# Deeper staging ring and an in-flight limit for the embedding-row gathers on the GpSimd queue

A Trainium2 kernel in raw Bass, reviewed for correctness before it was run.

## The reference

~~~python
import numpy as np
import jax
import jax.numpy as jnp
def _softmax(x, axis=-1):
    return jax.nn.softmax(x, axis=axis)
def _gelu(x):
    return jax.nn.gelu(x, approximate=True)
def _silu(x):
    return jax.nn.silu(x)
def _sigmoid(x):
    return jax.nn.sigmoid(x)
def _layernorm(x, axis=-1, eps=1e-05):
    m = jnp.mean(x, axis=axis, keepdims=True)
    v = jnp.var(x, axis=axis, keepdims=True)
    return (x - m) / jnp.sqrt(v + eps)
def _scatter_add(tgt, idx, src, axis=0):
    return tgt.at[idx].add(src)
def _segment_sum(src, seg, n):
    return jax.ops.segment_sum(src, seg, n)
kernel_name = 'mk_dlrm_tower_d1_rec_r8_ffe6a9'
def setup_inputs(seed: int=0):
    np.random.seed(seed)
    _w = jnp.asarray
    def _rec_inputs():
        import jax
        import jax.numpy as jnp
        _tk = jax.random.key(seed)
        dense_ctx = jax.random.normal(jax.random.fold_in(_tk, 190), (1024, 16), jnp.float32)
        ids = jnp.stack([jax.random.randint(jax.random.fold_in(_tk, 200 + f), (1024,), 0, v, jnp.int32) for f, v in enumerate([1250, 1250, 1000, 125000, 12500, 12500, 1250, 125000, 125000, 1000, 1000, 12500, 12500, 12500, 1000, 1000, 1000, 1000, 1250, 1000, 1000, 1250, 1250, 1000, 1000, 12500, 12500, 1000, 1250, 12500, 1000, 1250])], axis=1)
        tbl_0 = 0.05 * jax.random.normal(jax.random.fold_in(_tk, 500 + 0), (1250, 64), jnp.float32)
        tbl_1 = 0.05 * jax.random.normal(jax.random.fold_in(_tk, 500 + 1), (1250, 64), jnp.float32)
        tbl_2 = 0.05 * jax.random.normal(jax.random.fold_in(_tk, 500 + 2), (1000, 64), jnp.float32)
        tbl_3 = 0.05 * jax.random.normal(jax.random.fold_in(_tk, 500 + 3), (125000, 64), jnp.float32)
        tbl_4 = 0.05 * jax.random.normal(jax.random.fold_in(_tk, 500 + 4), (12500, 64), jnp.float32)
        tbl_5 = 0.05 * jax.random.normal(jax.random.fold_in(_tk, 500 + 5), (12500, 64), jnp.float32)
        tbl_6 = 0.05 * jax.random.normal(jax.random.fold_in(_tk, 500 + 6), (1250, 64), jnp.float32)
        tbl_7 = 0.05 * jax.random.normal(jax.random.fold_in(_tk, 500 + 7), (125000, 64), jnp.float32)
        tbl_8 = 0.05 * jax.random.normal(jax.random.fold_in(_tk, 500 + 8), (125000, 64), jnp.float32)
        tbl_9 = 0.05 * jax.random.normal(jax.random.fold_in(_tk, 500 + 9), (1000, 64), jnp.float32)
        tbl_10 = 0.05 * jax.random.normal(jax.random.fold_in(_tk, 500 + 10), (1000, 64), jnp.float32)
        tbl_11 = 0.05 * jax.random.normal(jax.random.fold_in(_tk, 500 + 11), (12500, 64), jnp.float32)
        tbl_12 = 0.05 * jax.random.normal(jax.random.fold_in(_tk, 500 + 12), (12500, 64), jnp.float32)
        tbl_13 = 0.05 * jax.random.normal(jax.random.fold_in(_tk, 500 + 13), (12500, 64), jnp.float32)
        tbl_14 = 0.05 * jax.random.normal(jax.random.fold_in(_tk, 500 + 14), (1000, 64), jnp.float32)
        tbl_15 = 0.05 * jax.random.normal(jax.random.fold_in(_tk, 500 + 15), (1000, 64), jnp.float32)
        tbl_16 = 0.05 * jax.random.normal(jax.random.fold_in(_tk, 500 + 16), (1000, 64), jnp.float32)
        tbl_17 = 0.05 * jax.random.normal(jax.random.fold_in(_tk, 500 + 17), (1000, 64), jnp.float32)
        tbl_18 = 0.05 * jax.random.normal(jax.random.fold_in(_tk, 500 + 18), (1250, 64), jnp.float32)
        tbl_19 = 0.05 * jax.random.normal(jax.random.fold_in(_tk, 500 + 19), (1000, 64), jnp.float32)
        tbl_20 = 0.05 * jax.random.normal(jax.random.fold_in(_tk, 500 + 20), (1000, 64), jnp.float32)
        tbl_21 = 0.05 * jax.random.normal(jax.random.fold_in(_tk, 500 + 21), (1250, 64), jnp.float32)
        tbl_22 = 0.05 * jax.random.normal(jax.random.fold_in(_tk, 500 + 22), (1250, 64), jnp.float32)
        tbl_23 = 0.05 * jax.random.normal(jax.random.fold_in(_tk, 500 + 23), (1000, 64), jnp.float32)
        tbl_24 = 0.05 * jax.random.normal(jax.random.fold_in(_tk, 500 + 24), (1000, 64), jnp.float32)
        tbl_25 = 0.05 * jax.random.normal(jax.random.fold_in(_tk, 500 + 25), (12500, 64), jnp.float32)
        tbl_26 = 0.05 * jax.random.normal(jax.random.fold_in(_tk, 500 + 26), (12500, 64), jnp.float32)
        tbl_27 = 0.05 * jax.random.normal(jax.random.fold_in(_tk, 500 + 27), (1000, 64), jnp.float32)
        tbl_28 = 0.05 * jax.random.normal(jax.random.fold_in(_tk, 500 + 28), (1250, 64), jnp.float32)
        tbl_29 = 0.05 * jax.random.normal(jax.random.fold_in(_tk, 500 + 29), (12500, 64), jnp.float32)
        tbl_30 = 0.05 * jax.random.normal(jax.random.fold_in(_tk, 500 + 30), (1000, 64), jnp.float32)
        tbl_31 = 0.05 * jax.random.normal(jax.random.fold_in(_tk, 500 + 31), (1250, 64), jnp.float32)
        _rk = jax.random.fold_in(_tk, 7)
        W_top1 = 0.0441942 * jax.random.normal(jax.random.fold_in(_tk, 801), (512, 512), jnp.float32)
        W_top2 = 0.0441942 * jax.random.normal(jax.random.fold_in(_tk, 802), (512, 256), jnp.float32)
        W_top3 = 0.0625 * jax.random.normal(jax.random.fold_in(_tk, 803), (256, 1), jnp.float32)
        b_top1 = jnp.zeros((512,), jnp.float32)
        b_top2 = jnp.zeros((256,), jnp.float32)
        return (dense_ctx, ids, tbl_0, tbl_1, tbl_2, tbl_3, tbl_4, tbl_5, tbl_6, tbl_7, tbl_8, tbl_9, tbl_10, tbl_11, tbl_12, tbl_13, tbl_14, tbl_15, tbl_16, tbl_17, tbl_18, tbl_19, tbl_20, tbl_21, tbl_22, tbl_23, tbl_24, tbl_25, tbl_26, tbl_27, tbl_28, tbl_29, tbl_30, tbl_31, W_top1, b_top1, W_top2, b_top2, W_top3)
    dense_ctx, ids, tbl_0, tbl_1, tbl_2, tbl_3, tbl_4, tbl_5, tbl_6, tbl_7, tbl_8, tbl_9, tbl_10, tbl_11, tbl_12, tbl_13, tbl_14, tbl_15, tbl_16, tbl_17, tbl_18, tbl_19, tbl_20, tbl_21, tbl_22, tbl_23, tbl_24, tbl_25, tbl_26, tbl_27, tbl_28, tbl_29, tbl_30, tbl_31, W_top1, b_top1, W_top2, b_top2, W_top3 = _rec_inputs()
    def _L0_rec_setup():
        import jax, jax.numpy as jnp
        import numpy as np
        BATCH = 256
        NUM_FIELDS = 32
        EMBED = 64
        NPAIRS = NUM_FIELDS * (NUM_FIELDS - 1) // 2
        ROW, COL = np.triu_indices(NUM_FIELDS, k=1)
        ROW = jnp.asarray(ROW)
        COL = jnp.asarray(COL)
        key = jax.random.key(seed)
        k1, k2 = jax.random.split(key)
        emb_inputs = jax.random.normal(k1, (BATCH, NUM_FIELDS, EMBED), dtype=jnp.float32)
        fan_in = NPAIRS * EMBED
        fan_out = EMBED * EMBED
        std = float(np.sqrt(2.0 / (fan_in + fan_out)))
        kernel = jax.random.normal(k2, (EMBED, NPAIRS, EMBED), dtype=jnp.float32) * std
        return {'emb_inputs': emb_inputs, 'kernel': kernel}
    _L0_rec_all = _L0_rec_setup()
    _L0_rec_in = {k: v for k, v in _L0_rec_all.items() if k in ('kernel',)}
    del _L0_rec_all
    return {'dense_ctx': dense_ctx, 'ids': ids, 'tbl_0': tbl_0, 'tbl_1': tbl_1, 'tbl_2': tbl_2, 'tbl_3': tbl_3, 'tbl_4': tbl_4, 'tbl_5': tbl_5, 'tbl_6': tbl_6, 'tbl_7': tbl_7, 'tbl_8': tbl_8, 'tbl_9': tbl_9, 'tbl_10': tbl_10, 'tbl_11': tbl_11, 'tbl_12': tbl_12, 'tbl_13': tbl_13, 'tbl_14': tbl_14, 'tbl_15': tbl_15, 'tbl_16': tbl_16, 'tbl_17': tbl_17, 'tbl_18': tbl_18, 'tbl_19': tbl_19, 'tbl_20': tbl_20, 'tbl_21': tbl_21, 'tbl_22': tbl_22, 'tbl_23': tbl_23, 'tbl_24': tbl_24, 'tbl_25': tbl_25, 'tbl_26': tbl_26, 'tbl_27': tbl_27, 'tbl_28': tbl_28, 'tbl_29': tbl_29, 'tbl_30': tbl_30, 'tbl_31': tbl_31, 'W_top1': W_top1, 'b_top1': b_top1, 'W_top2': W_top2, 'b_top2': b_top2, 'W_top3': W_top3, 'L0_rec_kernel': _L0_rec_in['kernel']}
def reference(dense_ctx, ids, tbl_0, tbl_1, tbl_2, tbl_3, tbl_4, tbl_5, tbl_6, tbl_7, tbl_8, tbl_9, tbl_10, tbl_11, tbl_12, tbl_13, tbl_14, tbl_15, tbl_16, tbl_17, tbl_18, tbl_19, tbl_20, tbl_21, tbl_22, tbl_23, tbl_24, tbl_25, tbl_26, tbl_27, tbl_28, tbl_29, tbl_30, tbl_31, W_top1, b_top1, W_top2, b_top2, W_top3, L0_rec_kernel):
    import jax
    import jax.numpy as jnp
    def _L0_rec_ref(emb_inputs, kernel):
        import jax, jax.numpy as jnp
        import numpy as np
        BATCH = 256
        NUM_FIELDS = 32
        EMBED = 64
        NPAIRS = NUM_FIELDS * (NUM_FIELDS - 1) // 2
        ROW, COL = np.triu_indices(NUM_FIELDS, k=1)
        ROW = jnp.asarray(ROW)
        COL = jnp.asarray(COL)
        p = emb_inputs[:, ROW]
        q = emb_inputs[:, COL]
        kp = jnp.einsum('bpj,ipj->bpi', p, kernel)
        outputs = jnp.sum(kp * q, axis=-1)
        return outputs[:, None, :]
    e = jnp.stack([tbl_0[ids[:, 0]], tbl_1[ids[:, 1]], tbl_2[ids[:, 2]], tbl_3[ids[:, 3]], tbl_4[ids[:, 4]], tbl_5[ids[:, 5]], tbl_6[ids[:, 6]], tbl_7[ids[:, 7]], tbl_8[ids[:, 8]], tbl_9[ids[:, 9]], tbl_10[ids[:, 10]], tbl_11[ids[:, 11]], tbl_12[ids[:, 12]], tbl_13[ids[:, 13]], tbl_14[ids[:, 14]], tbl_15[ids[:, 15]], tbl_16[ids[:, 16]], tbl_17[ids[:, 17]], tbl_18[ids[:, 18]], tbl_19[ids[:, 19]], tbl_20[ids[:, 20]], tbl_21[ids[:, 21]], tbl_22[ids[:, 22]], tbl_23[ids[:, 23]], tbl_24[ids[:, 24]], tbl_25[ids[:, 25]], tbl_26[ids[:, 26]], tbl_27[ids[:, 27]], tbl_28[ids[:, 28]], tbl_29[ids[:, 29]], tbl_30[ids[:, 30]], tbl_31[ids[:, 31]]], axis=1)
    z = _L0_rec_ref(e, L0_rec_kernel)
    z = z.reshape(z.shape[0], -1)
    h = jnp.concatenate([z, dense_ctx], axis=1)
    h = jnp.maximum(h @ W_top1 + b_top1, 0.0)
    h = jnp.maximum(h @ W_top2 + b_top2, 0.0)
    y = h @ W_top3
    return y
_drawn_inputs = setup_inputs
def setup_inputs(seed=0):
    import zlib
    import numpy as np
    out = dict(_drawn_inputs(seed))
    spreads = {'b_top1': (0.0, 0.1), 'b_top2': (0.0, 0.1)}
    factors = {'tbl_0': 8.0,
     'tbl_1': 8.0,
     'tbl_2': 8.0,
     'tbl_3': 8.0,
     'tbl_4': 8.0,
     'tbl_5': 8.0,
     'tbl_6': 8.0,
     'tbl_7': 8.0,
     'tbl_8': 8.0,
     'tbl_9': 8.0,
     'tbl_10': 8.0,
     'tbl_11': 8.0,
     'tbl_12': 8.0,
     'tbl_13': 8.0,
     'tbl_14': 8.0,
     'tbl_15': 8.0,
     'tbl_16': 8.0,
     'tbl_17': 8.0,
     'tbl_18': 8.0,
     'tbl_19': 8.0,
     'tbl_20': 8.0,
     'tbl_21': 8.0,
     'tbl_22': 8.0,
     'tbl_23': 8.0,
     'tbl_24': 8.0,
     'tbl_25': 8.0,
     'tbl_26': 8.0,
     'tbl_27': 8.0,
     'tbl_28': 8.0,
     'tbl_29': 8.0,
     'tbl_30': 8.0,
     'tbl_31': 8.0,
     'L0_rec_kernel': 8.0}
    for name, (base, spread) in spreads.items():
        noise = np.random.default_rng([zlib.crc32(name.encode()), seed]).standard_normal(out[name].shape)
        drawn = base * np.exp(spread * noise) if base else spread * noise
        out[name] = jnp.asarray(drawn.astype(out[name].dtype))
    for name, factor in factors.items():
        out[name] = (out[name] * factor).astype(out[name].dtype)
    return out
~~~

## The kernel before

This version passed the check below.

~~~python
import numpy as np
import concourse.bass as bass
import concourse.mybir as mybir
F32 = mybir.dt.float32
I32 = mybir.dt.int32
ALU = mybir.AluOpType
ACT = mybir.ActivationFunctionType
BATCH, FIELDS, EMBED, DENSE = 1024, 32, 64, 16
HID1, HID2 = 512, 256
P = 128
HALVES = 2
ROWS = BATCH // HALVES
BLOCKS = BATCH // P
GROUPS = FIELDS // 2
FOURS = FIELDS // 4
TILES = FIELDS * (FIELDS - 1) // 4
SLOTS = TILES // 2
FC = (2 * TILES + DENSE) // P
CHUNK_TILES = P // 2
N1, N2 = HID1 // P, HID2 // P
K_LOAD = 8
K_AHEAD = 3
KP_RING = 3
PROD_RING = 12
LAG = 3
RAW_RING = 4
WIDTH = 256
STAGES = (1, 1, 1, 1)
LAST = len(STAGES) - 1
STAGES_PER_HALF = ROWS // WIDTH
BATCH_UNITS = (4, 4, 4, 4)
MIX0_ODD, GROUP_AT, MIX0_EVEN, MIX1_AT, MIX1_RING = 0, 1, 2 * GROUPS + 1, 2 * GROUPS + 2, 4
PLACES = MIX1_AT + MIX1_RING
def mixed_fields(m, i):
    if m % 2 == 0:
        return (4 * m, 4 * m + 3) if i == 0 else (4 * m + 1, 4 * m + 3)
    return (4 * m + 2, 4 * m + 1) if i == 0 else (4 * m + 2, 4 * m)
def slot_order():
    order = []
    for k in range(2, GROUPS):
        for a in range(2 * (k // 2)):
            order.append(((2 * a, (k, None)), (2 * a + 1, (k, None))))
        if k >= 5 and (k % 4 == 1 or k == GROUPS - 1):
            m = 2 * ((k - 5) // 4) if k < GROUPS - 1 else FOURS - 2
            order.append(((4 * m, (2 * m + 1, None)), (4 * m + 1, (0, m))))
            order.append(((4 * m + 4, (0, m + 1)), (4 * m + 5, (2 * m + 3, None))))
            if m % 4 == 2:
                order.append(((4 * m - 6, (1, m - 2)), (4 * m - 1, (1, m - 1))))
                order.append(((4 * m + 2, (1, m)), (4 * m + 7, (1, m + 1))))
    return order
SLOT = slot_order()
assert len(SLOT) == SLOTS
assert all(a[0] % 2 == 0 and b[0] % 2 == 1 for a, b in SLOT)
def partners(tile):
    factor, m = tile[1]
    return (2 * factor, 2 * factor + 1) if m is None else mixed_fields(m, factor)
TILE = [tile for slot in SLOT for tile in slot]
assert len({frozenset((tile[0], f)) for tile in TILE for f in partners(tile)}) == 2 * TILES
def group_place(st, k):
    return GROUP_AT + GROUPS * (st % 2) + k
def mixed_place(i, m):
    if i == 0:
        return MIX0_ODD if m % 2 else MIX0_EVEN
    return MIX1_AT + m % MIX1_RING
def factor_place(st, tile):
    factor, m = tile[1]
    return group_place(st, factor) if m is None else mixed_place(factor, m)
def groups_of(tile):
    owner, (factor, m) = tile
    return [owner // 2, factor] if m is None else [owner // 2, 2 * m, 2 * m + 1]
LOOKUP = (0, 1, 2)
SMALL, SMALL_C = 1000, 8
HOT_PAUSE = 4
HOT_UNITS = 2 * SMALL_C * WIDTH // (2 * ROWS)
WARM = 9
HOT_FIRST, HOT_LAST_AT = 3, 0
DENSE_AT = 24
UNIT_SLOTS = ROWS // WIDTH
UNIT = [(st, s) for st in range(len(STAGES)) for s in range(0, SLOTS, UNIT_SLOTS)]
UNITS = len(UNIT)
CHUNK_UNITS = CHUNK_TILES // (2 * UNIT_SLOTS)
def unit_slots(u):
    return range(UNIT[u][1], UNIT[u][1] + UNIT_SLOTS)
def unit_at(st, s):
    return (st * SLOTS + s) // UNIT_SLOTS
def batches():
    out = []
    for st in range(len(STAGES)):
        for c in range(0, SLOTS // UNIT_SLOTS, CHUNK_UNITS):
            first, end = c, min(c + CHUNK_UNITS, SLOTS // UNIT_SLOTS)
            for n in BATCH_UNITS:
                out.append((st, unit_at(st, 0) + first, min(n, end - first)))
                first += out[-1][2]
            assert first == end
    return out
BATCHES = batches()
BATCH_OF = [b for b, (st, u, n) in enumerate(BATCHES) for i in range(n)]
def batch_tiles(b):
    st, first, n = BATCHES[b]
    return [(2 * s + q, u, i, q) for u in range(first, first + n) for i, s in enumerate(unit_slots(u))
            for q in range(2)]
def summed_behind(b):
    st, first, n = BATCHES[b + 1]
    return first + min(LAG, n) - 1
def chunk_end(st, c):
    t = min((c + 1) * CHUNK_TILES, TILES) - 1
    return BATCH_OF[unit_at(st, t // 2)]
def mix_unit(st, m):
    k = min(2 * m + 2, GROUPS - 1)
    return unit_at(st, next(s for s in range(SLOTS) if SLOT[s][0][1] == (k, None))) + 2
def mixed_free(st, m):
    places = [mixed_place(i, m) for i in range(2)]
    before = [u for u in range(mix_unit(st, m)) for s in unit_slots(u) for tile in SLOT[s]
              if tile[1][1] is not None and mixed_place(*tile[1]) in places]
    return max(before) + 1 if before else 0
def gather_order():
    gathers, events = [], []
    for st, n in enumerate(STAGES):
        for k in range(0, GROUPS, n):
            first = len(gathers)
            if st or k not in LOOKUP:
                gathers += [(g, st) for g in range(k, k + n)]
            events.append((st, k, n, range(first, len(gathers))))
    return gathers, events
GATHER, EVENT = gather_order()
EVENT_OF = [e for e, (st, k, n, raws) in enumerate(EVENT) for r in raws]
def lookup_of(e):
    st, k, n, raws = EVENT[e]
    return LOOKUP.index(k) if st == 0 and k in LOOKUP else None
def group_event(st, k):
    return next(e for e, (s, first, n, raws) in enumerate(EVENT) if s == st and first <= k < first + n)
TRANSPOSE_AT = [0, 0, 0, 1, 2, 4, 7, 10, 13, 16, 19, 23, 27, 31, 35, 39, 43, 47, 51, 55, 59, 61, 65, 69, 73, 77, 81,
                85, 89, 93, 97, 101, 105, 109, 113, 117, 121, 123, 127, 131, 135, 139, 143, 147, 151, 155, 159, 163,
                167, 171, 175, 179, 183, 185, 189, 193, 197, 201, 205, 209, 213, 217, 221, 225]
assert len(TRANSPOSE_AT) == len(EVENT)
assert all(TRANSPOSE_AT[group_event(UNIT[u][0], g)] <= u
           for u in range(UNITS) for s in unit_slots(u) for tile in SLOT[s] for g in groups_of(tile))
def events_at(u):
    return [e for e in range(len(EVENT)) if TRANSPOSE_AT[e] == u]
def fours_at(u):
    return [m for m in range(FOURS) if mix_unit(UNIT[u][0], m) == u]
def feature_place(t, n):
    c, i = divmod(t, CHUNK_TILES)
    return c, 32 * (i % 4) + 2 * (i // 4) + n
def dense_row(n):
    used = 2 * (TILES - (FC - 1) * CHUNK_TILES) // 4
    return 32 * (n // (32 - used)) + used + n % (32 - used)
def pairwise_tower(nc, dense, ids, hot_ids, row_no, small, tables, kd, ident_in, sel_in, w1, b1, w2, b2, w3, out):
    from contextlib import ExitStack
    ctx = ExitStack()
    with ctx:
        def sb(name, shape, dt=F32):
            return ctx.enter_context(nc.sbuf_tensor(name, shape, dt))
        def sem(name):
            return ctx.enter_context(nc.semaphore(name))
        ids_sb = sb("ids_sb", [P, BLOCKS, FIELDS], I32)
        raw = sb("raw", [P, RAW_RING, 2, 2, EMBED])
        pair = sb("pair", [P, PLACES, WIDTH])
        k_sb = sb("k_sb", [P, SLOTS, P])
        prod = sb("prod", [P, PROD_RING, 2, ROWS])
        z_sb = sb("z_sb", [P, FC, BATCH])
        w3_sb = sb("w3_sb", [P, N2, 32])
        hot_ids_sb = sb("hot_ids_sb", [P, len(LOOKUP), 2 * WIDTH], I32)
        row_sb = sb("row_sb", [P, SMALL_C])
        b1_sb = sb("b1_sb", [P, N1])
        b2_sb = sb("b2_sb", [P, N2])
        ident = sb("ident", [P, P])
        ones_sel = sb("ones_sel", [P, 64])
        T_SLOTS = len(LOOKUP) * 2 * SMALL_C * EMBED // P
        table_sb = k_sb[:, SLOTS - T_SLOTS:SLOTS, :].rearrange("p a n -> p (a n)").rearrange(
            "p (i n c e) -> p i n c e", i=len(LOOKUP), n=2, c=SMALL_C)
        def hot(i, c):
            return prod[:, HOT_UNITS * i + c // 2, c % 2, :]
        W_SLOTS = (FC * HID1 + N1 * HID2) // P
        w1_sb = k_sb[:, 0:FC * N1, :].rearrange("p (c a) n -> p c (a n)", c=FC)
        w2_sb = k_sb[:, FC * N1:W_SLOTS, :].rearrange("p (c a) n -> p c (a n)", c=N1)
        h1_sb = prod[:, 0:4, :, :].rearrange("p (h a) b n -> p h (a b) n", h=HALVES)
        h2_sb = prod[:, 4:6, :, :]
        y_sb = prod[:, 6, 0, :]
        kp = [ctx.enter_context(nc.psum_tensor(f"kp{i}", [P, 2, ROWS], F32)) for i in range(KP_RING)]
        z_ps = ctx.enter_context(nc.psum_tensor("z_ps", [P, WIDTH], F32))
        tr_ps = ctx.enter_context(nc.psum_tensor("tr_ps", [P, ROWS], F32))
        K_LOADS = [(0, K_LOAD // 2), (K_LOAD // 2, K_LOAD)]
        K_LOADS += [(j, min(j + K_LOAD, SLOTS)) for j in range(K_LOAD, SLOTS, K_LOAD)]
        K_LOAD_AT = {first: j for j, (first, end) in enumerate(K_LOADS)}
        ids_in = sem("ids_in")
        ids_rest_in = sem("ids_rest_in")
        zeros_ready = sem("zeros_ready")
        consts_in = sem("consts_in")
        row_no_in = sem("row_no_in")
        hot_ids_in = [sem(f"hot_ids_in{i}") for i in range(len(LOOKUP))]
        table_in = [sem(f"table_in{i}") for i in range(len(LOOKUP))]
        table_rest_in = [sem(f"table_rest_in{i}") for i in range(len(LOOKUP))]
        hot_ready = sem("hot_ready")
        raw_in = [sem(f"raw_in{i}") for i in range(RAW_RING)]
        k_in = [sem(f"k_in{j}") for j in range(len(K_LOADS))]
        weights_in = sem("weights_in")
        dense_in = sem("dense_in")
        transposed = sem("transposed")
        evacuated = sem("evacuated")
        mixed_copied = sem("mixed_copied")
        mixed_in = [sem(f"mixed_in{i}") for i in range(MIX1_RING)]
        kp_done = sem("kp_done")
        prod_done = sem("prod_done")
        reduced = sem("reduced")
        z_out = sem("z_out")
        z_last = sem("z_last")
        mlp_done = sem("mlp_done")
        mlp_out = sem("mlp_out")
        y_stored = sem("y_stored")
        def event_ps(e):
            return z_ps if e == 1 else tr_ps
        MLP = [(1, h, n) for h in range(HALVES) for n in range(N1)]
        MLP += [(2, h, n) for h in range(HALVES) for n in range(N2)] + [(3, 0, 0)]
        def mlp_at(layer, h, n):
            return MLP.index((layer, h, n))
        def mixed_use(st, m):
            return st * (FOURS // MIX1_RING) + m // MIX1_RING
        block = ctx.enter_context(nc.Block())
        @block.sync
        def _(sp):
            def load_k(j):
                first, end = K_LOADS[j]
                sp.dma_start(k_sb[:, first:end, :], kd[:, first:end, :]).then_inc(k_in[j], 16)
            def mix_across(st, m):
                sp.wait_ge(evacuated, group_event(st, 2 * m) + 1)
                if mixed_free(st, m):
                    sp.wait_ge(prod_done, mixed_free(st, m))
                low, high = slice(0, 64), slice(64, 128)
                to, of = (low, high) if m % 2 == 0 else (high, low)
                sp.dma_start(pair[to, mixed_place(1, m), :], pair[of, group_place(st, 2 * m), :]).then_inc(mixed_in[m % MIX1_RING], 16)
            def load_hot_ids(i):
                sp.dma_start(hot_ids_sb[:, i, :],
                             hot_ids[i:i + 1, :].broadcast_to([P, 2 * WIDTH])).then_inc(hot_ids_in[i], 16)
            def load_tables(i):
                half = SMALL_C // 2
                sp.dma_start(table_sb[:, i, :, 0:half, :], small[:, i, :, 0:half, :]).then_inc(table_in[i], 16)
                sp.dma_start(table_sb[:, i, :, half:, :], small[:, i, :, half:, :]).then_inc(table_rest_in[i], 16)
            load_hot_ids(0)
            sp.dma_start(row_sb[:, :], row_no).then_inc(row_no_in, 16)
            load_tables(0)
            for i in range(1, len(LOOKUP)):
                load_hot_ids(i)
                load_tables(i)
            load_k(0)
            for i in range(len(LOOKUP)):
                sp.wait_ge(table_in[i], 16)
                sp.wait_ge(table_rest_in[i], 16)
            for j in range(1, K_AHEAD):
                load_k(j)
            for u in range(UNITS):
                st, s = UNIT[u]
                for m in fours_at(u):
                    mix_across(st, m)
                if u == DENSE_AT:
                    sp.wait_ge(kp_done, u + 1)
                    sp.dma_start(z_sb[:, FC - 1, :], dense).then_inc(dense_in, 16)
                if st == 0 and s in K_LOAD_AT and K_LOAD_AT[s] + K_AHEAD < len(K_LOADS):
                    sp.wait_ge(kp_done, u + 1)
                    load_k(K_LOAD_AT[s] + K_AHEAD)
                if st == LAST and s == W_SLOTS:
                    sp.wait_ge(kp_done, u)
                    sp.dma_start(w1_sb, w1).then_inc(weights_in, 16)
                    sp.dma_start(w2_sb, w2).then_inc(weights_in, 16)
                    sp.dma_start(w3_sb[:, :, :], w3).then_inc(weights_in, 16)
                    sp.dma_start(b1_sb[:, :], b1).then_inc(weights_in, 16)
                    sp.dma_start(b2_sb[:, :], b2).then_inc(weights_in, 16)
        @block.gpsimd
        def _(pool):
            nc.gpsimd.memset(z_sb[:, 0, 0:WIDTH], 0.0).then_inc(zeros_ready, 1)
            pool.wait_ge(ids_in, 16)
            for r, (g, b) in enumerate(GATHER):
                if b and not GATHER[r - 1][1]:
                    pool.wait_ge(ids_rest_in, 16)
                if r >= RAW_RING and EVENT_OF[r - RAW_RING] != (EVENT_OF[r - RAW_RING - 1] if r > RAW_RING else None):
                    pool.wait_ge(transposed, EVENT_OF[r - RAW_RING] + 1)
                for i in range(2):
                    for n in range(2):
                        f = 2 * g + n
                        nc.gpsimd.indirect_dma_start(
                            raw[:, r % RAW_RING, i, n, :], None, tables[f],
                            bass.IndirectOffsetOnAxis(ap=ids_sb[:, 2 * b + i, f:f + 1], axis=0),
                        ).then_inc(raw_in[r % RAW_RING], 16)
        @block.scalar
        def _(act):
            act.dma_start(ids_sb[:, 0:WIDTH // P, :], ids[:, 0:WIDTH // P, :]).then_inc(ids_in, 16)
            act.dma_start(ident[:, :], ident_in).then_inc(consts_in, 16)
            act.dma_start(ones_sel[:, :], sel_in).then_inc(consts_in, 16)
            act.dma_start(ids_sb[:, WIDTH // P:, :], ids[:, WIDTH // P:, :]).then_inc(ids_rest_in, 16)
            def evacuate(e):
                st, k, n, raws = EVENT[e]
                if st >= 2 and k == 0:
                    act.wait_ge(prod_done, unit_at(st - 1, 0))
                act.wait_ge(transposed, e + 1)
                nc.scalar.activation(pair[:, group_place(st, k):group_place(st, k) + n, :],
                                     event_ps(e)[:, 0:n * WIDTH].rearrange("p (n w) -> p n w", n=n),
                                     ACT.Copy).then_inc(evacuated, 1)
            def mix_copies(st, m):
                act.wait_ge(evacuated, group_event(st, 2 * m + 1) + 1)
                if mixed_free(st, m):
                    act.wait_ge(prod_done, mixed_free(st, m))
                a, b = mixed_place(0, m), mixed_place(1, m)
                k = group_place(st, 2 * m)
                one, both = (slice(0, 64), slice(64, 128)) if m % 2 == 0 else (slice(64, 128), slice(0, 64))
                nc.scalar.activation(pair[one, a, :], pair[one, k, :], ACT.Copy).then_inc(mixed_copied, 1)
                nc.scalar.activation(pair[both, a:b + 1:b - a, :],
                                     pair[both, k + 1:k + 2, :].broadcast_to([64, 2, WIDTH]),
                                     ACT.Copy).then_inc(mixed_copied, 1)
            def features_out(st, c):
                act.wait_ge(reduced, chunk_end(st, c) + 1)
                nc.scalar.activation(z_sb[:, c, st * WIDTH:(st + 1) * WIDTH], z_ps[:, :], ACT.Copy).then_inc(z_out, 1)
            for u in range(UNITS):
                st, s = UNIT[u]
                for c in range(FC - 1):
                    if u == summed_behind(chunk_end(st, c)) + 1:
                        features_out(st, c)
                for e in events_at(u):
                    evacuate(e)
                for m in fours_at(u):
                    mix_copies(st, m)
            act.wait_ge(weights_in, 5 * 16)
            for i in range(len(MLP)):
                layer, h, n = MLP[i]
                src = kp[(UNITS + i) % KP_RING]
                act.wait_ge(mlp_done, i + 1)
                if i == 0:
                    act.wait_ge(reduced, len(BATCHES))
                if layer == 1:
                    nc.scalar.activation(h1_sb[:, h, n, :], src[:, 0, :], ACT.Relu,
                                         bias=b1_sb[:, n:n + 1]).then_inc(mlp_out, 1)
                elif layer == 2:
                    nc.scalar.activation(h2_sb[:, h, n, :], src[:, 0, :], ACT.Relu,
                                         bias=b2_sb[:, n:n + 1]).then_inc(mlp_out, 1)
                else:
                    nc.scalar.activation(y_sb[0:64, :], src[0:64, 0, :], ACT.Copy).then_inc(mlp_out, 1)
            act.wait_ge(mlp_out, len(MLP))
            act.dma_start(out, y_sb[0:64:32, :]).then_inc(y_stored, 16)
            act.wait_ge(y_stored, 16)
        @block.vector
        def _(dve):
            def add_dense(st):
                dve.wait_ge(reduced, chunk_end(st, FC - 1) + 1)
                dve.wait_ge(dense_in, 16)
                last = z_sb[:, FC - 1, st * WIDTH:(st + 1) * WIDTH]
                nc.vector.tensor_tensor(last, z_ps[:, :], last, ALU.add).then_inc(z_last, 1)
            def wait_factors(st, tiles):
                for owner, (k, m) in tiles:
                    if m is None:
                        dve.wait_ge(evacuated, group_event(st, k) + 1)
                    else:
                        dve.wait_ge(mixed_copied, 2 * (st * FOURS + m + 1))
                        if k == 1:
                            dve.wait_ge(mixed_in[m % MIX1_RING], 16 * (mixed_use(st, m) + 1))
            def make_hot(i):
                dve.wait_ge(hot_ids_in[i], 16)
                for c in range(SMALL_C):
                    if (i or c) and c % HOT_PAUSE == 0:
                        dve.wait_ge(hot_ready, SMALL_C * i + c)
                    nc.vector.tensor_scalar(hot(i, c), hot_ids_sb[:, i, :], row_sb[:, c:c + 1], None,
                                            ALU.is_equal).then_inc(hot_ready, 1)
            dve.wait_ge(row_no_in, 16)
            for i in range(HOT_FIRST):
                make_hot(i)
            for u in range(UNITS):
                st, s = UNIT[u]
                if u < PROD_RING and u % HOT_UNITS == 0:
                    dve.wait_ge(transposed, group_event(0, LOOKUP[u // HOT_UNITS]) + 1)
                if st and u == summed_behind(chunk_end(st - 1, FC - 1)) + 1:
                    add_dense(st - 1)
                if u >= PROD_RING and BATCH_OF[u - PROD_RING] != BATCH_OF[u - PROD_RING - 1]:
                    dve.wait_ge(reduced, BATCH_OF[u - PROD_RING] + 1)
                tiles = [tile for x in unit_slots(u) for tile in SLOT[x]]
                if len({factor_place(st, tile) for tile in tiles}) == 1:
                    wait_factors(st, tiles[:1])
                    place = factor_place(st, tiles[0])
                    dve.wait_ge(kp_done, u + 1)
                    nc.vector.tensor_tensor(
                        prod[:, u % PROD_RING, :, :].rearrange("p q (i n) -> p (q i) n", i=UNIT_SLOTS),
                        kp[u % KP_RING][:, :, :].rearrange("p q (i n) -> p (q i) n", i=UNIT_SLOTS),
                        pair[:, place:place + 1, :].broadcast_to([P, 2 * UNIT_SLOTS, WIDTH]),
                        ALU.mult).then_inc(prod_done, 1)
                else:
                    wait_factors(st, tiles)
                    dve.wait_ge(kp_done, u + 1)
                    for i in range(UNIT_SLOTS):
                        a, b = [factor_place(st, tile) for tile in tiles[2 * i:2 * i + 2]]
                        last = nc.vector.tensor_tensor(prod[:, u % PROD_RING, :, i * WIDTH:(i + 1) * WIDTH],
                                                       kp[u % KP_RING][:, :, i * WIDTH:(i + 1) * WIDTH],
                                                       pair[:, a:b + 1:b - a, :], ALU.mult)
                    last.then_inc(prod_done, 1)
                if HOT_FIRST < len(LOOKUP) and u == HOT_LAST_AT:
                    make_hot(HOT_FIRST)
            add_dense(LAST)
        @block.tensor
        def _(pe):
            pe.wait_ge(zeros_ready, 1)
            for i in range(WARM):
                nc.tensor.matmul(kp[KP_RING - 1][:, 1, 0:WIDTH], z_sb[:, 0, 0:P], z_sb[:, 0, 0:WIDTH],
                                 start=True, stop=True)
            def transpose_event(e):
                st, k, n, raws = EVENT[e]
                if e > 1:
                    pe.wait_ge(evacuated, e if e > 2 else 1)
                lookup = lookup_of(e)
                if lookup is not None:
                    pe.wait_ge(table_in[lookup], 16)
                    for c in range(SMALL_C):
                        if c == SMALL_C // 2:
                            pe.wait_ge(table_rest_in[lookup], 16)
                        pe.wait_ge(hot_ready, SMALL_C * lookup + c + 1)
                        for i in range(2):
                            last = nc.tensor.matmul(event_ps(e)[64 * i:64 * i + 64, 0:WIDTH], table_sb[:, lookup, i, c, :],
                                                    hot(lookup, c)[:, i * WIDTH:(i + 1) * WIDTH],
                                                    start=(c == 0), stop=(c == SMALL_C - 1), skip_group_check=True)
                for r in raws:
                    if r == 0:
                        pe.wait_ge(consts_in, 2 * 16)
                    g, b = GATHER[r]
                    pe.wait_ge(raw_in[r % RAW_RING], (r // RAW_RING + 1) * 4 * 16)
                    for i in range(2):
                        to = (g - k) * WIDTH + i * P
                        last = nc.tensor.transpose(event_ps(e)[:, to:to + P],
                                                   raw[:, r % RAW_RING, i, :, :].rearrange("p a n -> p (a n)"),
                                                   ident[:, :])
                last.then_inc(transposed, 1)
            def products(u):
                st, s = UNIT[u]
                if u >= KP_RING:
                    pe.wait_ge(prod_done, u - KP_RING + 1)
                for i, x in enumerate(unit_slots(u)):
                    if st == 0 and x in K_LOAD_AT:
                        pe.wait_ge(k_in[K_LOAD_AT[x]], 16)
                    for q in range(2):
                        owner = SLOT[x][q][0]
                        rows = slice(64 * q, 64 * q + 64)
                        pe.wait_ge(evacuated, group_event(st, owner // 2) + 1)
                        last = nc.tensor.matmul(kp[u % KP_RING][:, q, i * WIDTH:(i + 1) * WIDTH], k_sb[rows, x, :],
                                                pair[rows, group_place(st, owner // 2), :],
                                                start=True, stop=True)
                last.then_inc(kp_done, 1)
            def reductions(b):
                st, first, n = BATCHES[b]
                tiles = batch_tiles(b)
                c = tiles[0][0] // CHUNK_TILES
                if tiles[0][0] == 0 and st:
                    pe.wait_ge(z_last, st)
                elif tiles[0][0] and tiles[0][0] % CHUNK_TILES == 0:
                    pe.wait_ge(z_out, st * (FC - 1) + c)
                pe.wait_ge(prod_done, first + n)
                for t, u, i, q in tiles:
                    g = t % 4
                    col = 2 * ((t % CHUNK_TILES) // 4)
                    last = nc.tensor.matmul(z_ps[32 * g:32 * g + 32, :], ones_sel[:, 30 - col:62 - col],
                                            prod[:, u % PROD_RING, q, i * WIDTH:(i + 1) * WIDTH],
                                            start=(t % CHUNK_TILES < 4),
                                            stop=(t % CHUNK_TILES >= CHUNK_TILES - 4 or t >= TILES - 4),
                                            skip_group_check=True)
                last.then_inc(reduced, 1)
            def mlp_step(i):
                layer, h, n = MLP[i]
                after = (h + 1) * STAGES_PER_HALF
                if i < KP_RING:
                    pe.wait_ge(prod_done, UNITS + i - KP_RING + 1)
                else:
                    pe.wait_ge(mlp_out, i - KP_RING + 1)
                dst = kp[(UNITS + i) % KP_RING]
                if layer == 1:
                    for c in range(FC):
                        if c < FC - 1:
                            pe.wait_ge(z_out, (after - 1) * (FC - 1) + c + 1)
                        else:
                            pe.wait_ge(z_last, after)
                        last = nc.tensor.matmul(dst[:, 0, :], w1_sb[:, c, n * P:(n + 1) * P],
                                                z_sb[:, c, h * ROWS:(h + 1) * ROWS],
                                                start=(c == 0), stop=(c == FC - 1))
                elif layer == 2:
                    for c in range(N1):
                        pe.wait_ge(mlp_out, mlp_at(1, h, c) + 1)
                        last = nc.tensor.matmul(dst[:, 0, :], w2_sb[:, c, n * P:(n + 1) * P], h1_sb[:, h, c, :],
                                                start=(c == 0), stop=(c == N1 - 1))
                else:
                    for c in range(N2):
                        for half in range(HALVES):
                            pe.wait_ge(mlp_out, mlp_at(2, half, c) + 1)
                            last = nc.tensor.matmul(dst[32 * half:32 * half + 32, 0, :], w3_sb[:, c, :],
                                                    h2_sb[:, half, c, :], start=(c == 0), stop=(c == N2 - 1),
                                                    skip_group_check=True)
                last.then_inc(mlp_done, 1)
            for u in range(UNITS):
                for e in events_at(u):
                    transpose_event(e)
                products(u)
                b = BATCH_OF[u]
                if b and u == summed_behind(b - 1):
                    reductions(b - 1)
            pe.wait_ge(weights_in, 5 * 16)
            mlp_step(0)
            reductions(len(BATCHES) - 1)
            for i in range(1, len(MLP)):
                mlp_step(i)
def kernel(**inputs):
    import numpy as _np
    import concourse.bacc as _bacc
    from concourse import mybir as _mybir
    from concourse.bass_utils import run_bass_kernel_spmd as _run
    tables = [_np.asarray(inputs[f"tbl_{f}"]) for f in range(FIELDS)]
    small = [f for f in range(FIELDS) if tables[f].shape[0] == SMALL][:2 * len(LOOKUP)]
    others = [f for f in range(FIELDS) if f not in small]
    field_at = [small.pop(0) if i // 2 in LOOKUP else others.pop(0) for i in range(FIELDS)]
    tables = [tables[f] for f in field_at]
    small = _np.zeros((2 * len(LOOKUP), P * SMALL_C, EMBED), _np.float32)
    for i in range(len(LOOKUP)):
        for n in range(2):
            small[2 * i + n, 0:SMALL] = tables[2 * LOOKUP[i] + n]
    small = small.reshape(len(LOOKUP), 2, P, SMALL_C, EMBED).transpose(2, 0, 1, 3, 4)
    pair_no = {}
    for r in range(FIELDS):
        for c in range(r + 1, FIELDS):
            pair_no[(r, c)] = len(pair_no)
    pairs = len(pair_no)
    kin = _np.asarray(inputs["L0_rec_kernel"])
    k_order = _np.zeros((SLOTS, 2, 2), _np.int64)
    w1_rows = _np.zeros((FC, P), _np.int64)
    for s in range(SLOTS):
        for q in range(2):
            owner = SLOT[s][q][0]
            for n, partner in enumerate(partners(SLOT[s][q])):
                first, second = field_at[owner], field_at[partner]
                p = pair_no[(min(first, second), max(first, second))]
                k_order[s, owner % 2, n] = p if first < second else pairs + p
                w1_rows[feature_place(2 * s + q, n)] = p
    dense = _np.asarray(inputs["dense_ctx"])
    dense_rows = _np.zeros((P, BATCH), dense.dtype)
    for n in range(DENSE):
        w1_rows[FC - 1, dense_row(n)] = pairs + n
        dense_rows[dense_row(n)] = dense[:, n]
    kt = _np.concatenate([kin.transpose(2, 1, 0), kin], axis=1)
    kt = kt[:, k_order.reshape(-1), :].reshape(EMBED, SLOTS, 2, 2, EMBED)
    kd = kt.transpose(2, 0, 1, 3, 4).reshape(P, SLOTS, P)
    w1 = _np.asarray(inputs["W_top1"])[w1_rows.reshape(-1)].reshape(FC, P, HID1).transpose(1, 0, 2)
    w2 = _np.asarray(inputs["W_top2"]).reshape(N1, P, HID2).transpose(1, 0, 2)
    w3 = _np.zeros((P, N2, 32), _np.float32)
    w3[:, :, 0] = _np.asarray(inputs["W_top3"]).reshape(N2, P).transpose(1, 0)
    b1 = _np.asarray(inputs["b_top1"]).reshape(N1, P).transpose(1, 0)
    b2 = _np.asarray(inputs["b_top2"]).reshape(N2, P).transpose(1, 0)
    ids_in = _np.asarray(inputs["ids"])[:, field_at]
    ids = ids_in.reshape(BLOCKS, P, FIELDS).transpose(1, 0, 2)
    hot_ids = _np.stack([ids_in[0:WIDTH, 2 * k:2 * k + 2].transpose(1, 0).reshape(-1) for k in LOOKUP])
    row_no = _np.arange(P * SMALL_C, dtype=_np.float32).reshape(P, SMALL_C)
    sel = _np.zeros((P, 64), _np.float32)
    sel[0:64, 30] = 1.0
    sel[64:128, 31] = 1.0
    arrays = {"dense": dense_rows, "ids": ids, "hot_ids": hot_ids, "row_no": row_no, "small": small, "ident": _np.eye(P, dtype=_np.float32), "sel": sel}
    for f in range(FIELDS):
        arrays[f"tbl_{f}"] = tables[f]
    arrays.update(kd=kd, w1=w1, b1=b1, w2=w2, b2=b2, w3=w3)
    nc = _bacc.Bacc("TRN2", target_bir_lowering=False, num_devices=1)
    feed, ap = {}, {}
    for name, a in arrays.items():
        a = _np.ascontiguousarray(a)
        feed[f"in_{name}"] = a
        ap[name] = nc.dram_tensor(f"in_{name}", a.shape, _mybir.dt.from_np(a.dtype), kind="ExternalInput").ap()
    out = nc.dram_tensor("out_y", (HALVES, ROWS), _mybir.dt.float32, kind="ExternalOutput").ap()
    pairwise_tower(nc, ap["dense"], ap["ids"], ap["hot_ids"], ap["row_no"], ap["small"], [ap[f"tbl_{f}"] for f in range(FIELDS)], ap["kd"],
                   ap["ident"], ap["sel"], ap["w1"], ap["b1"], ap["w2"], ap["b2"], ap["w3"], out)
    r = _run(nc, [feed], core_ids=[0])
    return r.results[0]["out_y"].reshape(BATCH, 1)
~~~

## The change

The change doubles the ring of raw gather buffers from four to eight, so that gathers can run further ahead of the TensorE transposes that drain them. To keep the GpSimd queue from piling up too many indirect DMAs at once, it adds a sliding window. Before each gather is issued, the queue waits until the gather `WINDOW` places earlier has landed, so at most three are outstanding. The wait reuses the existing `raw_in` semaphores, with the target computed from the flat gather number.

~~~diff
--- before.py
+++ after.py
@@ -22,9 +22,9 @@
 K_AHEAD = 3
 KP_RING = 3
 PROD_RING = 12
 LAG = 3
-RAW_RING = 4
+RAW_RING = 8
 WIDTH = 256
 STAGES = (1, 1, 1, 1)
 LAST = len(STAGES) - 1
 STAGES_PER_HALF = ROWS // WIDTH
@@ -73,8 +73,9 @@
 HOT_PAUSE = 4
 HOT_UNITS = 2 * SMALL_C * WIDTH // (2 * ROWS)
 WARM = 9
 HOT_FIRST, HOT_LAST_AT = 3, 0
+WINDOW = 3
 DENSE_AT = 24
 UNIT_SLOTS = ROWS // WIDTH
 UNIT = [(st, s) for st in range(len(STAGES)) for s in range(0, SLOTS, UNIT_SLOTS)]
 UNITS = len(UNIT)
@@ -276,8 +277,12 @@
                     pool.wait_ge(transposed, EVENT_OF[r - RAW_RING] + 1)
                 for i in range(2):
                     for n in range(2):
                         f = 2 * g + n
+                        before = 4 * r + 2 * i + n - WINDOW
+                        if before >= 0:
+                            pool.wait_ge(raw_in[before // 4 % RAW_RING],
+                                         16 * (4 * (before // 4 // RAW_RING) + before % 4 + 1))
                         nc.gpsimd.indirect_dma_start(
                             raw[:, r % RAW_RING, i, n, :], None, tables[f],
                             bass.IndirectOffsetOnAxis(ap=ids_sb[:, 2 * b + i, f:f + 1], axis=0),
                         ).then_inc(raw_in[r % RAW_RING], 16)
~~~

## The check

The check is the build for the chip, then a run in the instruction-level simulator with its race detector on. The run must end, and the outputs must be finite and agree with the reference within bounds. The ways it can end:

A. it passes
B. a data race: two accesses to the same memory (SBUF, PSUM or DRAM) that nothing orders, a PSUM bank conflict among them
C. a semaphore race: a wait that different increments can meet, or an increment or clear that is not ordered with a wait and can change what the wait sees
D. deadlock or hang: instructions wait on each other for ever, whether the build finds the cycle, the simulator stops, or the run times out
E. NaN or inf turns up in an output or on the way
F. wrong values: finite, but they differ from the reference by more than the check allows
G. a read of memory that was never written or still holds another tile's data, or an access out of bounds
H. the build refuses the kernel: no space, an operand or instruction that the hardware rules do not allow, or a check of the builder such as low-precision accumulation
I. the chip stops the program with an error

## The review, before the run

Only `RAW_RING` and the new wait in the GpSimd block differ from a version that passed, so the review covers what those two touch.

**Space.** `raw` grows from 4096 to 8192 bytes per partition. With `k_sb` 63488, `prod` 49152, `pair` 38912, `z_sb` 16384, `hot_ids_sb` 6144 and the small tiles, the total is about 184 KB. The Trainium skill page on SBUF gives about 208 KiB usable. Semaphores rise by four to 57. Safe.

**Reuse of raw slots.** GATHER has 61 entries: 13 in stage 0 and 16 in each of the other three stages. `EVENT_OF[r]` is r+3, because the three lookup events gather nothing. For r ≥ 8 the queue executes `pool.wait_ge(transposed, EVENT_OF[r - RAW_RING] + 1)`, which covers the transpose that read slot r%8. The inequality with the previous event always holds, so no trip skips that wait. Safe.

**The TensorE side.** `pe.wait_ge(raw_in[r % RAW_RING], (r // RAW_RING + 1) * 4 * 16)` asks for all four gathers of the generation. The next generation on that semaphore is issued only after `transposed` has passed. The full count of 64 per generation therefore has one meaning. Safe.

**Deadlock.** The gather waited on has always been issued three places earlier and needs nothing further from the queue. The larger ring only relaxes the dependence on `transposed`. The highest target is 512. No cycle found.

**Shapes, offsets, numerics.** The gathers keep their shapes, and the transposes still index by `r % RAW_RING`. No arithmetic changes. The wait on `ids_rest_in` is untouched.

**The new wait.** With j = 4r + 2i + n, the wait concerns gather j−3 on `raw_in[before // 4 % RAW_RING]`, with target `16 * (4 * (before // 4 // RAW_RING) + before % 4 + 1)`. Four gathers share each semaphore. The targets within a generation are therefore 16, 32, 48 and 64 above its base, and the first three are partial counts.

Take r = 0. Gathers 0, 1 and 2 are issued with no wait between them, and all increment `raw_in[0]`. Before gather 3 the queue waits for `raw_in[0]` ≥ 16, meaning "gather 0 has landed". Gathers 1 and 2 may also be in flight on that same semaphore. Either can supply the 16, or the count can be a mixture of all three.

The next wait, for 32, can be met by any mixture of gathers 0 to 3. The wait for 48 is equally open. Only the wait for 64 is determined. This repeats for every r whose partial targets are awaited.

Nothing else orders the increments. The Trainium skill page "DMA: Bandwidth & Descriptors" says that on the software path all 16 engines each post +1, that engines finish independently, and that DMAs in one queue are not ordered in completion. It warns about this very case of two in-flight DMAs sharing a semaphore, and prescribes one semaphore per in-flight slot.

No data read hangs on the early wait, so outputs would stay right. The check, however, runs with a race detector, and a wait that several unordered increments can satisfy is a semaphore race in itself.

The rest of the kernel avoids the pattern carefully. `table_in` and `table_rest_in` are separate, each K load has its own `k_in[j]`, and `consts_in` and `weights_in` are awaited only at their full sum. `mixed_in` is reused only after its earlier copy was consumed.

The remaining hope is that the detector treats gathers on one queue as completing in order. That would leave the kernel clean.

**Least trusted place:** `pool.wait_ge(raw_in[before // 4 % RAW_RING], ...)`, first at j = 3.

Chances: A 22%, B 3%, C 70%, D 2%, E 0.5%, F 0.5%, G 0.5%, H 1%, I 0.5%.

Forecast: C

## The result

The version failed with a semaphore race.

~~~text
SemaphoreRace: Pool (I-216) waits for semaphore $115 raw_in0 >= 16, which can be met by Pool (I-207) (incremented it to 16) and also by Pool (I-213) (incremented it to 48): on hardware the wait may pass after either.
~~~

## The repair

A later version passed the same check. Against the failing version:

~~~diff
--- before.py
+++ after.py
@@ -74,7 +74,6 @@
 HOT_UNITS = 2 * SMALL_C * WIDTH // (2 * ROWS)
 WARM = 9
 HOT_FIRST, HOT_LAST_AT = 3, 0
-WINDOW = 3
 DENSE_AT = 24
 UNIT_SLOTS = ROWS // WIDTH
 UNIT = [(st, s) for st in range(len(STAGES)) for s in range(0, SLOTS, UNIT_SLOTS)]
@@ -276,12 +275,10 @@
                 if r >= RAW_RING and EVENT_OF[r - RAW_RING] != (EVENT_OF[r - RAW_RING - 1] if r > RAW_RING else None):
                     pool.wait_ge(transposed, EVENT_OF[r - RAW_RING] + 1)
                 for i in range(2):
+                    if i and r:
+                        pool.wait_ge(raw_in[(r - 1) % RAW_RING], ((r - 1) // RAW_RING + 1) * 4 * 16)
                     for n in range(2):
                         f = 2 * g + n
-                        before = 4 * r + 2 * i + n - WINDOW
-                        if before >= 0:
-                            pool.wait_ge(raw_in[before // 4 % RAW_RING],
-                                         16 * (4 * (before // 4 // RAW_RING) + before % 4 + 1))
                         nc.gpsimd.indirect_dma_start(
                             raw[:, r % RAW_RING, i, n, :], None, tables[f],
                             bass.IndirectOffsetOnAxis(ap=ids_sb[:, 2 * b + i, f:f + 1], axis=0),
~~~

## Which parts matter

Each of these was run through the same check:

- only the part of the repair at lines 279 to 284 (from `for n in range(2):`) of the failing version: passed the check

## Why

The fault is the wait that the change adds in front of each gather:

`pool.wait_ge(raw_in[before // 4 % RAW_RING],`
`16 * (4 * (before // 4 // RAW_RING) + before % 4 + 1))`

Its target assumes that a count names a gather: 16 for the first of a group, 32 for the second, 48 for the third. But all four gathers of group r increment the same `raw_in[r % RAW_RING]`, and with `WINDOW = 3` several are in flight when the wait runs. A semaphore counts arrivals and does not say whose they were.

Counted out for r = 0, with j = 4r + 2i + n:

- For j = 0, 1, 2, `before` is −3, −2, −1, so three gathers are issued with no wait between them. Their increments take `raw_in[0]` to 16, 32 and 48.
- For j = 3, `before` is 0, so the queue waits for `raw_in[0]` ≥ 16, which is meant to say that gather 0 has landed.

That is the wait in the message, `raw_in0 >= 16`. The tool saw Pool (I-207) bring the count to 16 and Pool (I-213) bring it to 48. By those values they are the first and third increments, so gathers 0 and 2 if increments followed issue order. Nothing makes gather 0 land before gather 2, so "on hardware the wait may pass after either".

By the same arithmetic the targets 32 and 48 of a group are open too, wherever they are awaited. Only 64, the sum of all four, has one meaning. The message shows only the first case.

The repair deletes `before` and its wait. The part run alone, at lines 279 to 284, passed; its span starts at `for n in range(2):`, where the new wait is put in, so it appears to hold the added lines and the deletion together. By the code it is the deletion that cures the race: the partial-count wait is gone, and no other code relied on it. TensorE waits for the full group with `pe.wait_ge(raw_in[r % RAW_RING], (r // RAW_RING + 1) * 4 * 16)`. Slot reuse is held by the wait on `transposed`.

The added lines, `if i and r:` and the wait on `((r - 1) // RAW_RING + 1) * 4 * 16`, are, by the code, not needed to remove the race (no run shown tests the deletion without them). They give the queue a limit again in a form that is sound, because the full count of the previous group is reached only when all four have landed. The next gathers on that semaphore come eight groups later. The limit is looser: counting from the code, up to six gathers can be outstanding before the wait (two and two, plus two of the next group), where the window aimed at three.

Removing `WINDOW = 3` only drops an unused constant. `RAW_RING = 8` stays in the repair and in the part run alone, so the deeper ring is not at fault. The same window with `RAW_RING = 4` would share semaphores in the same way (not run). One semaphore per in-flight gather would keep a window of three (not run).

The evidence does not show whether a limit on outstanding gathers is needed at all on the chip, or what it does to speed.

## On a chip

The wait could pass early on a chip: the Trainium skill page "DMA: Bandwidth & Descriptors" says that the engines of a DMA finish independently, and that with two DMAs in flight on one semaphore the later one's increments can fill the count. By the code the harm would be confined to the limit itself, letting a gather start before gather j−3 had landed; the data stays guarded by the full-count wait on `raw_in` and the wait on `transposed`. Nothing shown says whether exceeding the limit would hurt.

## The review in hindsight

The review was right, and named the exact wait that the tool reported. What decided it was working out r = 0 with numbers: "Gathers 0, 1 and 2 are issued with no wait between them, and all increment `raw_in[0]`. Before gather 3 the queue waits for `raw_in[0]` ≥ 16". From there it asked which increments could supply the 16.

It also separated the partial targets 16, 32 and 48 from the full 64, which is the distinction the added wait in the repair is built on. Its clearance of the deeper ring, by space, slot reuse and the TensorE wait, is borne out by the passing run that keeps `RAW_RING = 8`.

It left open that the detector might treat one queue's gathers as completing in order. The run settles that it does not for these gathers. No real flaw shows.

## What to carry to other kernels

When a wait is added on a semaphore that several DMAs share, list every DMA that may be in flight on it at that point. If they were issued with no wait between them and the target is below the sum of all their increments, the wait does not name one of them, even when all were issued in order from one queue. Wait for the full sum of a group, with the next user of that semaphore held back, or give each in-flight transfer its own semaphore. Check this also for waits that only throttle: the race detector refused this one even though no data depended on it.
